# A change to a kernel

A Trainium2 kernel in raw Bass. Each change is traced through the code before it is run; then its result is given, and at the end why.

## The inputs

The reference program's inputs, by name, type and shape:

~~~text
x: float32 [2, 1024, 256]
cond_256: float32 [2, 64]
mask_SxS_bk1: bool [1024, 1024]
L0_cond_rms_w: float32 [256]
L0_cond_wg_W: float32 [256, 8]
L0_cond_wg_b: float32 [8]
L0_cond_gg_W: float32 [64, 8]
L0_cond_gg_b: float32 [8]
L0_cond_W1: float32 [8, 256, 512]
L0_cond_b1: float32 [8, 512]
L0_cond_W2: float32 [8, 512, 512]
L0_cond_b2: float32 [8, 512]
L0_cond_W3: float32 [8, 512, 256]
L0_cond_b3: float32 [8, 256]
L0_attn_Wqkv: float32 [256, 768]
L0_attn_bqkv: float32 [768]
L0_attn_Wg: float32 [256, 682]
L0_attn_bg: float32 [682]
L0_attn_Wu: float32 [256, 682]
L0_attn_bu: float32 [682]
L0_attn_Wd: float32 [682, 256]
L0_attn_bd: float32 [256]
L0_attn_g1: float32 [256]
L0_attn_b1: float32 [256]
L0_attn_g2: float32 [256]
L0_attn_b2: float32 [256]
L0_cond2_Wq: float32 [256, 256]
L0_cond2_Wk: float32 [256, 256]
L0_cond2_Wv: float32 [256, 256]
L0_cond2_Wo: float32 [256, 256]
L0_cond2_rms_scale: float32 [256]
L0_cond2_Wc: float32 [512, 64]
L0_cond2_bc: float32 [512]
L0_ffn_gate_w: float32 [16, 256]
L0_ffn_w_gate: float32 [16, 256, 128]
L0_ffn_w_up: float32 [16, 256, 128]
L0_ffn_w_down: float32 [16, 128, 256]
L0_ffn_sw_gate: float32 [256, 128]
L0_ffn_sw_up: float32 [256, 128]
L0_ffn_sw_down: float32 [128, 256]
~~~

## The kernel

This version passes the check below. Parts that the changes do not touch are left out, as marked.

~~~python
from contextlib import ExitStack
import concourse.bass as bass
from concourse import mybir
ALU = mybir.AluOpType
ACT = mybir.ActivationFunctionType
F32 = mybir.dt.float32
F32R = mybir.dt.float32r
BF16 = mybir.dt.bfloat16
I32 = mybir.dt.int32
U32 = mybir.dt.uint32
U8 = mybir.dt.uint8
AX = mybir.AxisListType
P = 128
GT = 512
ET = 256
PASSES = ((0, 0), (0, 1), (1, 0))
MASKED = -1e30
class Chain:
    def __init__(self, eng, sem):
        self.eng, self.sem, self.base, self.k = eng, sem, 0, 0
    def on(self, eng):
        self.eng = eng
        return self
    def link(self, ins):
        self.k += 1
        ins.then_inc(self.sem, 1)
        self.eng.wait_ge(self.sem, self.base + self.k)
def adaln_block(nc, d, out):
    T, D = d["x"].shape
    B = d["cond"].shape[0]
    S = T // B
    C = d["cond"].shape[1]
    NT, KC, G = T // P, D // P, T // GT
    TG = GT // P
    NB = NT // B
    E1, _, M1 = d["W1"].shape
    MC = M1 // P
    F = d["Wg"].shape[1]
    FC = -(-F // P)
    FR = F - (FC - 1) * P
    E2, _, H2 = d["w_gate"].shape
    HD = 16
    NH = D // HD
    HC = NH // KC
    VW = HD + 2
    LW = D + 2
    QT = S // P
    with ExitStack() as ctx:
        def sem(name):
            return ctx.enter_context(nc.semaphore(name))
        def sb(name, shape, dt=F32):
            return ctx.enter_context(nc.sbuf_tensor(name, shape, dt))
        psum = ctx.enter_context(nc.psum_tensor("psum", [P, 8, GT], F32))
# ... lines 54 to 59 left out
        TILES = 2 * T // ET + 2 * (E1 - 2) + 2
        LONG = (TILES + T // ET) * ET
        x_rows = nc.dram_tensor("x_rows", [LONG, D], F32, kind="Internal").ap()
        y_rows = nc.dram_tensor("y_rows", [LONG, D], F32, kind="Internal").ap()
# ... lines 64 to 75 left out
                def _(pe):
                    for u in range(KC * G):
                        k, g = u % KC, u // KC
                        if u >= 4:
                            pe.wait_ge(lo_done, n0 + u - 3)
                        for j in range(TG):
                            t = pe.transpose(ps[u % 4][:, j * P:(j + 1) * P],
                                             src[:, g * TG + j, k * P:(k + 1) * P], ident[:, :])
                        t.then_inc(turned, 1)
                @block.scalar
                def _(act):
                    for u in range(KC * G):
                        k, g = u % KC, u // KC
                        act.wait_ge(turned, n0 + u + 1)
                        act.activation(act_hi[:, k, g * GT:(g + 1) * GT], ps[u % 4][:, :],
                                       ACT.Copy).then_inc(hi_done, 1)
                @block.vector
                def _(dve):
                    for u in range(KC * G):
                        k, g = u % KC, u // KC
                        sl = slice(g * GT, (g + 1) * GT)
                        dve.wait_ge(hi_done, n0 + u + 1)
                        dve.tensor_tensor(act_lo[:, k, sl], ps[u % 4][:, :], act_hi[:, k, sl],
                                          ALU.subtract).then_inc(lo_done, 1)
        def norm_rows(chain, act_req, act_ack, n_done, var_ap, tmp, eps, scale=1.0):
            chain.link(chain.eng.tensor_scalar(tmp, var_ap, scale, eps, ALU.mult, ALU.add))
            chain.eng.tensor_copy(tmp, tmp).then_inc(act_req, 1)
            chain.eng.wait_ge(act_ack, n_done)
            chain.link(chain.eng.reciprocal(tmp, tmp))
        def stage_gate1():
            loaded, tok_in, w_in = [sem(f"g1_xT{g}") for g in range(G)], sem("g1_x"), sem("g1_w")
# ... lines 107 to 112 left out
            with ExitStack() as st:
                def sbl(name, shape, dt=F32):
                    return st.enter_context(nc.sbuf_tensor(name, shape, dt))
# ... lines 116 to 141 left out
                def _(sp):
# ... lines 143 to 151 left out
                    sp.wait_ge(idn, 8)
                    rows = x_rows[0:TILES * ET, :].rearrange("(p n) d -> p n d", p=P)
                    part = TILES * ET // P // 4
                    for n in range(4):
                        sp.dma_start(rows[:, n * part:(n + 1) * part, :],
                                     zero[:, :].unsqueeze(1).to_broadcast([P, part, D])).then_inc(filled, 16)
                @block.gpsimd
                def _(pool):
# ... lines 160 to 179 left out
                    for i in range(NT):
                        for n in range(2):
                            pool.indirect_dma_start(
                                out=x_rows, out_offset=bass.IndirectOffsetOnAxis(ap=place[:, i, n:n + 1], axis=0),
                                in_=xk[:, i, :], in_offset=None).then_inc(scattered, 16)
                    pool.wait_ge(scattered, 16 * 2 * NT)
                @block.scalar
                def _(act):
                    act.dma_start(xk[:, :, :], x_tok).then_inc(tok_in, 16)
                    act.wait_ge(tok_in, 16)
                    for i in range(NT):
                        if i:
                            act.wait_ge(sq, i)
                        act.activation(junk[:, :], xk[:, i, :], ACT.Square,
                                       accum_out=ss[:, i:i + 1]).then_inc(sq, 1)
                    act.wait_ge(root_in, 1)
                    act.activation(r[:, :], r[:, :], ACT.Sqrt).then_inc(root, 1)
                    act.wait_ge(ein, 1)
                    act.activation(w8[:, :, :], z[:, :, :], ACT.Exp).then_inc(eout, 1)
# ... lines 199 to 220 left out
                    ch.link(dve.tensor_tensor(z[:, :, :], ps[0][:, 0:NT * E1].rearrange("p (i e) -> p i e", i=NT),
                                              r[:, :].unsqueeze(2).to_broadcast([P, NT, E1]), ALU.mult))
                    for b in range(B):
                        ch.link(dve.tensor_tensor(z[:, b * NB:(b + 1) * NB, :], z[:, b * NB:(b + 1) * NB, :],
                                                  bb[:, b, :].unsqueeze(1).to_broadcast([P, NB, E1]), ALU.add))
                    ch.link(dve.tensor_reduce(mx[:, :], z[:, :, :], AX.X, ALU.max))
                    dve.tensor_tensor(z[:, :, :], z[:, :, :], mx[:, :].unsqueeze(2).to_broadcast([P, NT, E1]),
                                      ALU.subtract).then_inc(ein, 1)
                    dve.wait_ge(eout, 1)
                    ch.link(dve.tensor_reduce(sm[:, :], w8[:, :, :], AX.X, ALU.add))
                    ch.link(dve.reciprocal(sm[:, :], sm[:, :]))
                    ch.link(dve.tensor_tensor(w8[:, :, :], w8[:, :, :],
                                              sm[:, :].unsqueeze(2).to_broadcast([P, NT, E1]), ALU.mult))
                    for i in range(NT):
                        last = dve.max(top[:, i, :], w8[:, i, :])
                    ch.link(last)
                    for i in range(NT):
                        last = dve.max_index(idx[:, i, :], top[:, i, :], w8[:, i, :])
                    ch.link(last)
                    ch.link(dve.tensor_copy(idf[:, :, :], idx[:, :, :]))
                    dve.wait_ge(idn, 3)
                    dve.wait_ge(idn, 10)
                    for n in range(2):
                        ch.link(dve.tensor_tensor(oh[n][:, :, :], io[:, :].unsqueeze(1).to_broadcast([P, NT, E1]),
                                                  idf[:, :, n:n + 1].to_broadcast([P, NT, E1]), ALU.is_equal))
                    ch.link(dve.tensor_tensor(sel[:, :, :], oh[0][:, :, :], oh[1][:, :, :], ALU.add))
                    dve.tensor_reduce(selsum[:, :], sel[:, :, :].rearrange("p i e -> p e i"), AX.X,
                                      ALU.add).then_inc(selected, 1)
                    dve.wait_ge(ranked, 1)
                    ch.link(dve.tensor_copy(cnt[:, :], ps[2][:, NT * E1:(NT + 1) * E1]))
                    ch.link(dve.tensor_tensor(cmp_[:, :, :], cnt[:, :].unsqueeze(2).to_broadcast([P, E1, T // ET]),
                                              thr[:, :].unsqueeze(1).to_broadcast([P, E1, T // ET]), ALU.is_gt))
                    ch.link(dve.tensor_reduce(nt[:, :], cmp_[:, :, :], AX.X, ALU.add))
                    ch.link(dve.tensor_scalar(nt[:, :], nt[:, :], 2.0, None, ALU.max))
                    ch.link(dve.tensor_tensor(tri8[:, :, :], tri8[:, :, :],
                                              nt[:, :].unsqueeze(1).to_broadcast([P, E1, E1]), ALU.mult))
                    ch.link(dve.tensor_reduce(bt[:, :], tri8[:, :, :], AX.X, ALU.add))
                    ch.link(dve.tensor_copy(tiles[:, 0, :], nt[:, :]))
                    ch.link(dve.tensor_copy(tiles[:, 1, :], bt[:, :]))
                    ch.link(dve.tensor_reduce(sm[:, 0:1], nt[:, :], AX.X, ALU.add))
                    ch.link(dve.tensor_scalar(tiles[:, 2, 0:1], sm[:, 0:1], -1.0, float(LONG // ET - 1),
                                              ALU.mult, ALU.add))
                    ch.link(dve.tensor_scalar(bt[:, :], bt[:, :], float(ET), float(ET), ALU.mult, ALU.add))
                    ch.link(dve.tensor_tensor(pos[:, :, :], ps[2][:, 0:NT * E1].rearrange("p (i e) -> p i e", i=NT),
                                              bt[:, :].unsqueeze(1).to_broadcast([P, NT, E1]), ALU.add))
                    for n in range(2):
                        ch.link(dve.tensor_tensor(oh[n][:, :, :], oh[n][:, :, :], pos[:, :, :], ALU.mult))
                        ch.link(dve.tensor_reduce(pf[:, :, n], oh[n][:, :, :], AX.X, ALU.add))
                    dve.tensor_copy(place[:, :, :], pf[:, :, :]).then_inc(placed, 1)
                @block.tensor
                def _(pe):
                    pe.wait_ge(wready, 2)
                    for b in range(B):
                        last = pe.matmul(ps[1][:, b * E1:(b + 1) * E1], cTb[:, b, :], gg[:, :], start=True, stop=True)
                    last.then_inc(cbias, 1)
                    w2 = (wgh, wgl)
                    for i in range(NT):
                        if i % TG == 0:
                            pe.wait_ge(asplit, i // TG + 1)
                        for n, (k, (a, b)) in enumerate((k, p) for k in range(KC) for p in PASSES):
                            last = pe.matmul(ps[0][:, i * E1:(i + 1) * E1], actT[a][:, k, i * P:(i + 1) * P],
                                             w2[b][:, k, :], start=n == 0, stop=n == 3 * KC - 1)
                    last.then_inc(logit, 1)
                    pe.wait_ge(selected, 1)
                    pe.matmul(ps[2][:, 0:NT * E1], tri[:, :], sel[:, :, :].rearrange("p i e -> p (i e)"),
                              start=True, stop=False)
                    for k in range(1, NT):
                        pe.matmul(ps[2][:, k * E1:NT * E1], ones[:, :],
                                  sel[:, 0:NT - k, :].rearrange("p i e -> p (i e)"), start=False, stop=k == NT - 1)
                    pe.matmul(ps[2][:, NT * E1:(NT + 1) * E1], ones[:, :], selsum[:, :],
                              start=False, stop=True, skip_group_check=True).then_inc(ranked, 1)
        def stage_experts1():
            win, wsp = [sem(f"e1_win{n}") for n in range(3)], sem("e1_wsplit")
            wch = sem("e1_dve")
            xin, xturned, xhi, xsp = sem("e1_xin"), sem("e1_xturned"), sem("e1_xhi"), sem("e1_xsplit")
            h_ps, evac, h_hi, h_s = sem("e1_hps"), sem("e1_evac"), sem("e1_hhi"), sem("e1_hsplit")
            o_ps, o_add, stored, zeroed = sem("e1_ops"), sem("e1_oadd"), sem("e1_stored"), sem("e1_zeroed")
            unused = sem("e1_unused")
            O2, O3 = KC * M1, KC * M1 + MC * M1
            NW = O3 + MC * D
            PARTS = ((0, O2, KC), (O2, O3, MC), (O3, NW, MC))
            CH = 2 * MC
            CP = CH // 2
            TT = ET // P
            assert TT * D == GT and 2 * ET == GT and KC * ET == GT
            with ExitStack() as st:
                def sbl(name, shape, dt=F32):
                    return st.enter_context(nc.sbuf_tensor(name, shape, dt))
                raw = sbl("e1_raw", [P, NW])
                w = [[sbl(f"e1_w{p}{h}", [P, NW], F32R) for h in "hl"] for p in range(2)]
                h1 = [sbl(f"e1_h1{h}", [P, MC, ET], F32R) for h in "hl"]
                h2 = [sbl(f"e1_h2{h}", [P, MC, ET], F32R) for h in "hl"]
                u = sbl("e1_u", [P, CP, 2, ET])
                xg, xs = sbl("e1_xg", [P, TT, D]), [sbl(f"e1_xs{h}", [P, KC, ET], F32R) for h in "hl"]
                yo, nobody = sbl("e1_yo", [P, TT, D]), sbl("e1_nobody", [P, TT, D])
                rawb, bias = sbl("e1_rawb", [P, 2, MC]), sbl("e1_bias", [P, 2, 2, MC])
                rawb3, bias3 = sbl("e1_rawb3", [P, D]), sbl("e1_bias3", [P, 2, D])
                block = st.enter_context(nc.Block())
                def experts(eng, between, step):
                    def turn(t, last):
                        for par in range(2):
                            e = bass.ds(2 * t + par, 1)
                            count = eng.value_load(tiles[0:1, 0, e], min_val=2, max_val=T // ET)
                            first = eng.value_load(tiles[0:1, 1, e], min_val=0, max_val=TILES - 3)
                            step(first, par, 1 - par, (t, par, last))
                            between(t, par, last)
                            with eng.Fori(1, count) as i:
                                step(first + i, par, par, None)
                    with eng.Fori(0, E1 // 2 - 1) as t:
                        turn(t, False)
                    turn(E1 // 2 - 1, True)
                    count = eng.value_load(tiles[0:1, 0, E1 - 1:E1], min_val=2, max_val=T // ET)
                    first = eng.value_load(tiles[0:1, 1, E1 - 1:E1], min_val=0, max_val=TILES - 3)
                    return first + count
                rows = lambda v, n: v.rearrange("(n j p) d -> p n j d", p=P, j=TT)[:, bass.ds(n, 1), :, :]
                tile4 = lambda v: v[:, :, :].unsqueeze(1)
                @block.sync
                def _(sp):
                    def load_weights(e):
                        for n, (name, (o, o_end, c)) in enumerate(zip(("W1", "W2", "W3"), PARTS)):
                            src = d[name].rearrange("e (c p) n -> p e c n", p=P)[:, bass.ds(e, 1), :, :]
                            sp.dma_start(raw[:, o:o_end].rearrange("p (a c n) -> p a c n", a=1, c=c),
                                         src).then_inc(win[n], 16)
                            if n == 0:
                                for m in range(2):
                                    sp.dma_start(rawb[:, m:m + 1, :],
                                                 d[f"b{m + 1}_cols"][:, bass.ds(e, 1), :]).then_inc(win[n], 16)
                            if n == 2:
                                sp.dma_start(rawb3[:, :], d["b3"].rearrange("e d -> (e d)")[bass.ds(e * D, D)]
                                             .partition_broadcast(P)).then_inc(win[n], 16)
                    def load_rows(n):
                        sp.dma_start(tile4(xg), rows(x_rows, n)).then_inc(xin, 16)
                    def store_rows(n):
                        sp.wait_ge(o_add, n + 2)
                        sp.dma_start(rows(y_rows, n), tile4(yo)).then_inc(stored, 16)
                    def step(n, par, par3, _):
                        sp.wait_ge(xturned, n + 1)
                        load_rows(n + 2)
                        store_rows(n)
                    def between(t, par, last):
                        if last:
                            return
                        e = 2 * t + par
                        sp.wait_ge(wsp, 3 * (e + 2))
                        load_weights(e + 2)
                    load_weights(0)
                    load_rows(1)
                    sp.wait_ge(wsp, 3)
                    load_weights(1)
                    n = experts(sp, between, step)
                    store_rows(n)
                @block.tensor
                def _(pe):
                    def turn_rows(n):
                        pe.wait_ge(xin, (n + 1) * 16)
                        for k in range(KC):
                            for j in range(TT):
                                last = pe.transpose(ps[5][:, k * ET + j * P:k * ET + (j + 1) * P],
                                                    xg[:, j, k * P:(k + 1) * P], ident[:, :])
                        last.then_inc(xturned, 1)
                    def hidden(wt, o, kc, src, n, half):
                        for m in range(MC):
                            c = half * MC + m
                            if m % 2 == 0:
                                pe.wait_ge(evac, n * CH + c + 2)
                            bank = ps[c // 2][:, (c % 2) * ET:(c % 2 + 1) * ET]
                            for k in range(kc):
                                if half and m == 0 and k % 2 == 0:
                                    pe.wait_ge(h_s, (n + 1) * CP + k // 2 + 1)
                                for i, (a, b) in enumerate(PASSES):
                                    last = pe.matmul(bank, wt[a][:, o + k * M1 + m * P:o + k * M1 + (m + 1) * P],
                                                     src[b][:, k, :], start=k + i == 0, stop=k == kc - 1 and i == 2)
                            last.then_inc(h_ps, 1)
                    def layer3(wt, n):
                        pe.wait_ge(h_s, (n + 1) * CP)
                        pe.wait_ge(o_add, n + 1)
                        for j in range(TT):
                            for i, (k, (a, b)) in enumerate((k, p) for k in range(MC) for p in PASSES):
                                last = pe.matmul(ps[4][:, j * D:(j + 1) * D], h2[a][:, k, j * P:(j + 1) * P],
                                                 wt[b][:, O3 + k * D:O3 + (k + 1) * D],
                                                 start=i == 0, stop=i == 3 * MC - 1)
                        last.then_inc(o_ps, 1)
                    def step(n, par, par3, at):
                        if at is not None:
                            pe.wait_ge(wsp, (2 * at[0] + at[1] + 1) * 3)
                        pe.wait_ge(xsp, n + 1)
                        hidden(w[par], 0, KC, xs, n, 0)
                        layer3(w[par3], n)
                        turn_rows(n + 1)
                        hidden(w[par], O2, MC, h1, n, 1)
                    turn_rows(0)
                    pe.wait_ge(zeroed, 5)
                    n = experts(pe, lambda *_: None, step)
                    layer3(w[1], n)
                @block.scalar
                def _(act):
                    act.nop().then_inc(evac, CH)
                    def rows_hi(n):
                        act.wait_ge(xturned, n + 1)
                        act.activation(xs[0][:, :, :], ps[5][:, :].rearrange("p (k t) -> p k t", k=KC),
                                       ACT.Copy).then_inc(xhi, 1)
                    def step(n, par, par3, at):
                        if at is not None:
                            act.wait_ge(wsp, (2 * at[0] + at[1] + 1) * 3)
                        for c in range(CH):
                            if c == MC:
                                rows_hi(n + 1)
                            if c % 2 == 0:
                                act.wait_ge(h_ps, n * CH + c + 2)
                                act.wait_ge(h_s, n * CP + c // 2 + 1)
                            act.activation(u[:, c // 2, c % 2, :], ps[c // 2][:, (c % 2) * ET:(c % 2 + 1) * ET],
                                           ACT.Relu, bias=bias[:, par, c // MC, c % MC:c % MC + 1]).then_inc(evac, 1)
                    rows_hi(0)
                    experts(act, lambda *_: None, step)
                @block.gpsimd
                def _(pool):
                    for v in (h2[0][:, :, :], h2[1][:, :, :], w[1][0][:, O3:NW], w[1][1][:, O3:NW]):
                        pool.memset(v.bitcast(F32), 0.0).then_inc(zeroed, 1)
                    pool.memset(bias3[:, 1, :], 0.0).then_inc(zeroed, 1)
                    pool.nop().then_inc(h_s, CP)
                    pool.memset(nobody[:, :, :], 0.0).then_inc(zeroed, 1)
                    pool.wait_ge(zeroed, 6)
                    count = pool.value_load(tiles[0:1, 0, E1 - 1:E1], min_val=2, max_val=T // ET)
                    first = pool.value_load(tiles[0:1, 1, E1 - 1:E1], min_val=0, max_val=TILES - 3)
                    with pool.Fori(first + count + 1, LONG // ET) as n:
                        pool.dma_start(rows(y_rows, n), tile4(nobody)).then_inc(unused, 16)
                    def step(n, par, par3, _):
                        for c in range(CP):
                            h = (h1, h2)[c // (CP // 2)]
                            k = 2 * (c % (CP // 2))
                            pool.wait_ge(h_hi, n * CP + c + 1)
                            pool.tensor_tensor(h[1][:, k:k + 2, :], u[:, c, :, :], h[0][:, k:k + 2, :],
                                               ALU.subtract).then_inc(h_s, 1)
                    n = experts(pool, lambda *_: None, step)
                    left = pool.value_load(tiles[0:1, 2, 0:1], min_val=1, max_val=LONG // ET)
                    pool.wait_ge(unused, left * 16)
                    pool.wait_ge(stored, n * 16 + 32)
                @block.vector
                def _(dve):
                    ch = Chain(dve, wch)
                    dve.nop().then_inc(o_add, 1)
                    dve.nop().then_inc(stored, 16)
                    def split_weights(par, e, n):
                        o, o_end, _ = PARTS[n]
                        dve.wait_ge(win[n], (e + 1) * (48, 16, 32)[n])
                        if n == 0:
                            ch.link(dve.tensor_copy(bias[:, par, :, :], rawb[:, :, :]))
                        if n == 2:
                            ch.link(dve.tensor_copy(bias3[:, par, :], rawb3[:, :]))
                        ch.link(dve.tensor_copy(w[par][0][:, o:o_end], raw[:, o:o_end]))
                        dve.tensor_tensor(w[par][1][:, o:o_end], raw[:, o:o_end], w[par][0][:, o:o_end],
                                          ALU.subtract).then_inc(wsp, 1)
                    def rows_lo(n):
                        dve.wait_ge(xhi, n + 1)
                        dve.tensor_tensor(xs[1][:, :, :], ps[5][:, :].rearrange("p (k t) -> p k t", k=KC),
                                          xs[0][:, :, :], ALU.subtract).then_inc(xsp, 1)
                    def hi(n, c):
                        h = (h1, h2)[c // (CP // 2)]
                        k = 2 * (c % (CP // 2))
                        dve.wait_ge(evac, (n + 1) * CH + 2 * c + 2)
                        dve.tensor_copy(h[0][:, k:k + 2, :], u[:, c, :, :]).then_inc(h_hi, 1)
                    def output(n, par3):
                        dve.wait_ge(o_ps, n + 1)
                        dve.wait_ge(stored, (n + 1) * 16)
                        dve.tensor_tensor(yo[:, :, :], ps[4][:, :].rearrange("p (j d) -> p j d", j=TT),
                                          bias3[:, par3, :].unsqueeze(1).to_broadcast([P, TT, D]),
                                          ALU.add).then_inc(o_add, 1)
                    def step(n, par, par3, at):
                        def next_weights(part):
                            if at is not None and not (at[2] and at[1]):
                                if part == 0:
                                    ch.base, ch.k = before + (2 * at[0] + at[1]) * 5, 0
                                split_weights(1 - par, 2 * at[0] + at[1] + 1, part)
                        for c in range(CP // 2):
                            hi(n, c)
                        next_weights(0)
                        output(n, par3)
                        rows_lo(n + 1)
                        next_weights(1)
                        for c in range(CP // 2, CP):
                            hi(n, c)
                        next_weights(2)
                    for n in range(3):
                        split_weights(0, 0, n)
                    before = ch.k
                    rows_lo(0)
                    dve.wait_ge(zeroed, 5)
                    n = experts(dve, lambda *_: None, step)
                    output(n, 1)
        def stage_combine():
            gathered, added = [sem(f"co_in{g}") for g in range(G)], sem("co_add")
            with ExitStack() as st:
                two = st.enter_context(nc.sbuf_tensor("co_two", [P, NT, 2, D], F32))
                block = st.enter_context(nc.Block())
                @block.gpsimd
                def _(pool):
                    for i in range(NT):
                        for n in range(2):
                            pool.indirect_dma_start(
                                out=two[:, i, n, :], out_offset=None, in_=y_rows,
                                in_offset=bass.IndirectOffsetOnAxis(ap=place[:, i, n:n + 1], axis=0))\
                                .then_inc(gathered[i // TG], 16)
                @block.vector
                def _(dve):
                    for g in range(G):
                        dve.wait_ge(gathered[g], 16 * 2 * TG)
                        for i in range(g * TG, (g + 1) * TG):
                            dve.tensor_scalar(y[:, i, :], two[:, i, 0, :], top2[:, i, 0:1], None,
                                              ALU.mult).then_inc(added, 1)
                        dve.wait_ge(added, (g + 1) * TG)
                        for i in range(g * TG, (g + 1) * TG):
                            dve.scalar_tensor_tensor(out=y[:, i, :], in0=two[:, i, 1, :], scalar=top2[:, i, 1:2],
                                                     in1=y[:, i, :], op0=ALU.mult, op1=ALU.add)
        def weights_split(dve, ch, pairs, done):
            for raw, hi, lo in pairs:
                ch.link(dve.tensor_copy(hi, raw))
                dve.tensor_tensor(lo, raw, hi, ALU.subtract).then_inc(done, 1)
        def stage_linear_attention():
            kvh = [ctx.enter_context(nc.sbuf_tensor(f"la_kv{h}", [P, B, KC, LW], F32R)) for h in "hl"]
            w_in, wsp = sem("la_win"), sem("la_wsplit")
            qps, qu, qm, qe = sem("la_qps"), sem("la_qu"), sem("la_qm"), sem("la_qe")
            kps, kt, ke, ks = sem("la_kps"), sem("la_kt"), sem("la_ke"), sem("la_ks")
            kvps, kvs, ones = sem("la_kvps"), sem("la_kvs"), sem("la_ones")
            with ExitStack() as st:
                def sbl(name, shape, dt=F32):
                    return st.enter_context(nc.sbuf_tensor(name, shape, dt))
                raw = sbl("la_raw", [P, KC, 3 * D])
# ... lines 548 to 553 left out
                NQ = KC * G
                @block.sync
                def _(sp):
                    sp.dma_start(raw[:, :, :], d["Wqkv"].rearrange("(k p) n -> p k n", p=P)).then_inc(w_in, 16)
                    sp.dma_start(bq[:, :], d["bq_cols"]).then_inc(w_in, 16)
                    sp.dma_start(bkv[:, :], d["bqkv"][D:3 * D].partition_broadcast(P)).then_inc(w_in, 16)
# ... lines 560 to 570 left out
                    def project(i):
                        if i >= 2:
                            pe.wait_ge(kt, i - 1)
                        for n, (k, (a, b)) in enumerate((k, p) for k in range(KC) for p in PASSES):
                            last = pe.matmul(ps[2 + i % 2][:, :], actT[a][:, k, i * P:(i + 1) * P],
                                             w[b][:, k, D:3 * D], start=n == 0, stop=n == 3 * KC - 1)
                        last.then_inc(kps, 1)
# ... lines 578 to 606 left out
                def _(pool):
                    for p_ in range(2):
                        pool.memset(kt_s[p_][0][:, 2 * D:2 * D + 2].bitcast(F32), 0.0).then_inc(ones, 1)
                        pool.memset(kt_s[p_][1][:, 2 * D:2 * D + 2].bitcast(F32), 0.0).then_inc(ones, 1)
                    pool.wait_ge(ones, 4)
                    for p_ in range(2):
                        pool.memset(kt_s[p_][0][:, 2 * D:2 * D + 1].bitcast(F32), 1.0).then_inc(ones, 1)
# ... lines 614 to 668 left out
        def stage_linear_out(kvh):
            nps, nuse = sem("lo_ps"), sem("lo_used")
            req, ack, gin = sem("lo_req"), sem("lo_ack"), sem("lo_gin")
            with ExitStack() as st:
                def sbl(name, shape, dt=F32):
                    return st.enter_context(nc.sbuf_tensor(name, shape, dt))
# ... lines 675 to 679 left out
                def _(sp):
                    for n, name in enumerate(("g1", "be1")):
                        sp.dma_start(gb[:, n, :], d[name].partition_broadcast(P)).then_inc(gin, 16)
                @block.tensor
                def _(pe):
                    for i in range(NT):
                        if i >= 4:
                            pe.wait_ge(nuse, i - 3)
                        for n, (c, (a, b)) in enumerate((c, p) for c in range(KC) for p in PASSES):
                            last = pe.matmul(ps[i % 4][:, 0:LW], qp[a][:, c, i * P:(i + 1) * P],
                                             kvh[b][:, i // NB, c, :], start=n == 0, stop=n == 3 * KC - 1)
                        last.then_inc(nps, 1)
                @block.scalar
                def _(act):
                    act.wait_ge(req, 1)
                    act.activation(rstd[:, :], rstd[:, :], ACT.Sqrt).then_inc(ack, 1)
                @block.vector
                def _(dve):
                    ch = dve_chain.on(dve)
                    for i in range(NT):
                        dve.wait_ge(nps, i + 1)
                        ch.link(dve.tensor_scalar(den[:, i:i + 1], ps[i % 4][:, D:D + 1], 1e-6, None, ALU.add))
                        ch.link(dve.reciprocal(den[:, i:i + 1], den[:, i:i + 1]))
                        dve.scalar_tensor_tensor(out=y[:, i, :], in0=ps[i % 4][:, 0:D], scalar=den[:, i:i + 1],
                                                 in1=y[:, i, :], op0=ALU.mult, op1=ALU.add).then_inc(nuse, 1)
                    dve.wait_ge(nuse, NT)
                    dve.wait_ge(gin, 32)
                    layer_norm(ch, dve, (req, ack), y, stats, mv, rstd, gb, 1)
        def stage_feed_forward():
# ... lines 709 to 713 left out
            with ExitStack() as st:
                def sbl(name, shape, dt=F32):
                    return st.enter_context(nc.sbuf_tensor(name, shape, dt))
# ... lines 717 to 745 left out
                    def up(s):
                        g, m = s // FC, s % FC
                        for v, (wt, bank) in enumerate(((wg, ps[s % 2]), (wu, ps[2 + s % 2]))):
                            if s == 0:
                                pe.wait_ge(wsp, v + 1)
                            if s >= 2:
                                pe.wait_ge((sil, h32d)[v], s - 1)
                            for n, (k, (a, b)) in enumerate((k, p) for k in range(KC) for p in PASSES):
                                last = pe.matmul(bank[:, :], wt[a][:, k, m * P:(m + 1) * P],
                                                 actT[b][:, k, g * GT:(g + 1) * GT], start=n == 0,
                                                 stop=n == 3 * KC - 1)
                            last.then_inc(hps, 1)
                    def down(g):
                        if g == 0:
                            pe.wait_ge(wsp, 4)
                        pe.wait_ge(hsp, (g + 1) * FC)
                        for j in range(TG):
                            i = g * TG + j
                            if i >= 4:
                                pe.wait_ge(used, i - 3)
                            for n, (m, (a, b)) in enumerate((m, p) for m in range(FC) for p in PASSES):
                                last = pe.matmul(ps[4 + j][:, 0:D], hh[a][:, m, j * P:(j + 1) * P],
                                                 wd[b][:, m, :], start=n == 0, stop=n == 3 * FC - 1)
                            last.then_inc(ops, 1)
# ... lines 770 to 777 left out
                def _(act):
                    act.wait_ge(gin, 16 * 7)
                    for s in range(G * FC):
                        m = s % FC
                        act.wait_ge(hps, 2 * s + 1)
                        if s >= 2:
                            act.wait_ge(h32d, s - 1)
                        act.activation(sl_sb[:, s % 2, :], ps[s % 2][:, :], ACT.Silu,
                                       bias=bg[:, m:m + 1]).then_inc(sil, 1)
                    act.wait_ge(req, 1)
                    act.activation(rstd[:, :], rstd[:, :], ACT.Sqrt).then_inc(ack, 1)
                @block.gpsimd
                def _(pool):
                    pool.memset(bg[:, FC - 1:FC], 0.0).then_inc(padded, 1)
                    pool.memset(bu[:, FC - 1:FC], 0.0).then_inc(padded, 1)
                    for s in range(G * FC):
                        m = s % FC
                        pool.wait_ge(hhi, s + 1)
                        pool.tensor_tensor(hh[1][:, m, :], h32[:, s % 2, :], hh[0][:, m, :],
                                           ALU.subtract).then_inc(hsp, 1)
# ... lines 798 to 830 left out
                    def add(g):
                        for j in range(TG):
                            i = g * TG + j
                            dve.wait_ge(ops, i + 1)
                            dve.tensor_tensor(y[:, i, :], ps[4 + j][:, 0:D], y[:, i, :], ALU.add).then_inc(used, 1)
# ... lines 836 to 841 left out
        def stage_residual():
            xin, radd = [sem(f"re_x{g}") for g in range(G)], sem("re_add")
            with ExitStack() as st:
                xk = st.enter_context(nc.sbuf_tensor("re_xtok", [P, NT, D], F32))
                block = st.enter_context(nc.Block())
                @block.sync
                def _(sp):
                    for g in range(G):
                        sp.dma_start(xk[:, g * TG:(g + 1) * TG, :], x_tok[:, g * TG:(g + 1) * TG, :]).then_inc(xin[g], 16)
                @block.vector
                def _(dve):
                    for g in range(G):
                        sl = slice(g * TG, (g + 1) * TG)
                        dve.wait_ge(xin[g], 16)
                        dve.tensor_tensor(y[:, sl, :], y[:, sl, :], xk[:, sl, :], ALU.add).then_inc(radd, 1)
        def stage_project(kT, v_tok, n_live, live_at, mbias, pen, onesb, identb):
# ... lines 858 to 860 left out
            with ExitStack() as st:
                def sbl(name, shape, dt=F32):
                    return st.enter_context(nc.sbuf_tensor(name, shape, dt))
# ... lines 864 to 874 left out
                def _(sp):
                    for n, name in enumerate(("WqT", "WkT", "WvT")):
                        sp.dma_start(raw[:, n, :, :], d[name].rearrange("(k p) n -> p k n", p=P)).then_inc(w_in, 16)
                    sp.dma_start(m32[:, :, :], d["mask"].rearrange("(q p) t -> p q t", p=P)).then_inc(m_in, 16)
                @block.gpsimd
                def _(pool):
                    pool.memset(one[:, :], 1.0).then_inc(cset, 1)
                    pool.iota(rank[:, :], pattern=[[1, QT]], base=0, channel_multiplier=0,
                              allow_small_or_imprecise_dtypes=True).then_inc(cset, 1)
# ... lines 884 to 910 left out
                def _(act):
                    for u in range(2 * KC * G):
                        m, g = u // G % KC, u % G
                        dst = (qp, kT)[u // (KC * G)][0]
                        act.wait_ge(qps, u + 1)
                        act.activation(dst[:, m, g * GT:(g + 1) * GT], ps[u % 4][:, :], ACT.Copy).then_inc(qhi, 1)
                    for i in range(NT):
                        act.wait_ge(vps, i + 1)
                        act.activation(v_tok[:, i, :], ps[4 + i % 3][:, 0:D], ACT.Copy).then_inc(vev, 1)
# ... lines 920 to 956 left out
        def stage_attention(kT, v_tok, n_live, live_at, mbias, pen, identb):
# ... lines 958 to 961 left out
            with ExitStack() as st:
                def sbl(name, shape, dt=F32):
                    return st.enter_context(nc.sbuf_tensor(name, shape, dt))
# ... lines 965 to 970 left out
                NP = HC * P
# ... lines 972 to 978 left out
                NSTEP = QT * KC
                NS = B * NSTEP
                HB = GT // P
                SCALE = float(HD) ** -0.5
# ... lines 983 to 985 left out
                hs = lambda c: slice(c * HC, (c + 1) * HC)
                def key_tile(eng, part, b, c, jt):
                    return eng.tensor_tensor(
                        kb[part][:, b, c, :, :],
                        kT[part][:, c, bass.ds(b * S + jt * P, P)].unsqueeze(1).to_broadcast([P, HC, P]),
                        hm[:, :].unsqueeze(2).to_broadcast([P, HC, P]), ALU.mult)
# ... lines 992 to 1014 left out
                    def turn_over(j, s):
                        step = j * NS + s
                        pe.wait_ge(pex, step + 1)
                        pe.wait_ge(ptev, step + 1)
                        for h in range(HC):
                            last = pe.transpose(ptb[:, h, :], pn[:, s % 2, h * P:(h + 1) * P], ident[:, :])
                        last.then_inc(ptps, 1)
                    def values(j, s):
                        b, u, c = at(s)
                        step = j * NS + s
                        pe.wait_ge(ptev, step + 2)
                        pe.wait_ge(added, step + NS - 1)
                        for h in range(HC):
                            last = pe.matmul(ps[6 + s % 2][:, h * (HD + 1):(h + 1) * (HD + 1)],
                                             pT[:, s % 2, h, :], vb[:, b, c * HC + h, :],
                                             start=True, stop=True)
                        last.then_inc(pvps, 1)
# ... lines 1032 to 1045 left out
                    def exponentials(j, s):
                        step = j * NS + s
                        act.wait_ge(moved, step + NS + 1)
                        act.wait_ge(sub, step + 3)
                        act.activation(pn[:, s % 2, :], pn[:, s % 2, :], ACT.Exp, scale=SCALE).then_inc(pex, 1)
# ... lines 1051 to 1073 left out
                    def scale(j, s):
                        b, u, c = at(s)
                        step = j * NS + s
                        pool.wait_ge(pex, step + 1)
                        pool.wait_ge(added, step + 1)
                        pool.tensor_tensor(acc[:, b, u, hs(c), :], acc[:, b, u, hs(c), :],
                                           pn[:, s % 2, NP:NP + HC].unsqueeze(2).to_broadcast([P, HC, HD + 1]),
                                           ALU.mult).then_inc(scaled, 1)
                    def factor(j, s):
                        b, u, c = at(s)
                        step = j * NS + s
                        pool.wait_ge(mnew, step + 1)
                        pool.wait_ge(scaled, step + 1)
                        pool.wait_ge(moved, step + 1)
                        pool.tensor_tensor(pn[:, s % 2, NP:NP + HC], mx[:, b, u, hs(c)], mn[:, s % 2, :],
                                           ALU.subtract).then_inc(diff, 1)
                        pool.wait_ge(diff, step + 1)
                        pool.tensor_copy(mx[:, b, u, hs(c)], mn[:, s % 2, :]).then_inc(moved, 1)
# ... lines 1092 to 1107 left out
                def _(dve):
# ... lines 1109 to 1112 left out
                    LAG = 4
                    def add(j, s):
                        b, u, c = at(s)
                        step = j * NS + s
                        dve.wait_ge(scaled, step + 3)
                        dve.wait_ge(pvps, step + 1)
                        dve.tensor_tensor(acc[:, b, u, hs(c), :],
                                          ps[6 + s % 2][:, 0:HC * (HD + 1)].rearrange("p (h e) -> p h e", e=HD + 1),
                                          acc[:, b, u, hs(c), :], ALU.add).then_inc(added, 1)
# ... lines 1122 to 1159 left out
        def stage_condition(xc, comb, E2):
            names = ("win", "wsp", "cin", "sil", "csb", "mod", "ops", "used", "sq", "req", "ack")
            w_in, wsp, cin, sil, csb, modp, ops, used, sq, req, ack = (sem(f"cd_{x}") for x in names)
            with ExitStack() as st:
                def sbl(name, shape, dt=F32):
                    return st.enter_context(nc.sbuf_tensor(name, shape, dt))
# ... lines 1166 to 1175 left out
                def _(sp):
                    sp.dma_start(raw[:, :, :], d["WoT"].rearrange("(k p) n -> p k n", p=P)).then_inc(w_in, 16)
                    sp.dma_start(wc[:, :], d["WcT"]).then_inc(cin, 16)
                    sp.dma_start(cT[:, :], d["condT"]).then_inc(cin, 16)
                    sp.dma_start(bc[:, :], d["bc"].partition_broadcast(P)).then_inc(cin, 16)
                    sp.dma_start(rs[:, :], d["rms_scale"].partition_broadcast(P)).then_inc(cin, 16)
                @block.tensor
                def _(pe):
                    pe.wait_ge(csb, 1)
                    for b in range(B):
                        pe.matmul(ps[4 + b][:, :], cb[:, b, :], wc[:, :], start=True, stop=True).then_inc(modp, 1)
                    pe.wait_ge(wsp, 1)
                    for i in range(NT):
                        if i >= 4:
                            pe.wait_ge(used, i - 3)
                        for n, (k, (a, b)) in enumerate((k, p) for k in range(KC) for p in PASSES):
                            last = pe.matmul(ps[i % 4][:, 0:D], actT[a][:, k, i * P:(i + 1) * P],
                                             w[b][:, k, :], start=n == 0, stop=n == 3 * KC - 1)
                        last.then_inc(ops, 1)
                @block.scalar
                def _(act):
                    act.wait_ge(cin, 64)
                    act.activation(cT[:, :], cT[:, :], ACT.Silu).then_inc(sil, 1)
                    for i in range(NT):
                        act.wait_ge(used, i + 1)
                        if i:
                            act.wait_ge(sq, i)
                        act.activation(junk[:, :], xc[:, i, :], ACT.Square, accum_out=ss[:, i:i + 1]).then_inc(sq, 1)
                    act.wait_ge(req, 1)
                    act.activation(r[:, :], r[:, :], ACT.Sqrt).then_inc(ack, 1)
# ... lines 1206 to 1230 left out
        def stage_gate2(xc, comb):
            names = ("gin", "sq", "gate_rows", "gps", "gsp", "lps", "ein", "eout", "isq", "iroot")
            gin, sq, r1, gps, gsp, lps, ein, eout, isq, iroot = (sem(f"g2_{x}") for x in names)
            with ExitStack() as st:
                def sbl(name, shape, dt=F32):
                    return st.enter_context(nc.sbuf_tensor(name, shape, dt))
# ... lines 1237 to 1244 left out
                def _(sp):
                    sp.dma_start(gw[:, :], d["gate_w"]).then_inc(gin, 16)
# ... lines 1247 to 1261 left out
                def _(pe):
                    pe.wait_ge(r1, 1)
                    for k in range(KC):
                        last = pe.transpose(ps[0][:, k * E2:(k + 1) * E2], gw[:, k * P:(k + 1) * P], ident[0:E2, 0:E2])
                    last.then_inc(gps, 1)
                    pe.wait_ge(gsp, 1)
                    for i in range(NT):
                        for n, (k, (a, b)) in enumerate((k, p) for k in range(KC) for p in PASSES):
                            last = pe.matmul(ps[1][:, i * E2:(i + 1) * E2], actT[a][:, k, i * P:(i + 1) * P],
                                             gT[b][:, k, :], start=n == 0, stop=n == 3 * KC - 1)
                    last.then_inc(lps, 1)
# ... lines 1273 to 1304 left out
        def stage_experts2(comb):
# ... lines 1306 to 1308 left out
            LAG = 2
            NE = E2 + 1
            NW = 2 * KC * H2 + D
            OU, OD = KC * H2, 2 * KC * H2
            SP_ = 2 * G
            HS = 4
            with ExitStack() as st:
                def sbl(name, shape, dt=F32):
                    return st.enter_context(nc.sbuf_tensor(name, shape, dt))
# ... lines 1318 to 1324 left out
                    def load(e, slot):
                        for name, o, c, n in (("w_gate", 0, KC, H2), ("w_up", OU, KC, H2), ("w_down", OD, 1, D)):
                            src = d[name].rearrange("e (c p) n -> p e c n", p=P)[:, bass.ds(e, 1), :, :]
                            sp.dma_start(raw[:, slot, o:o + c * n].rearrange("p (a c n) -> p a c n", a=1, c=c),
                                         src).then_inc(win[slot], 16)
# ... lines 1330 to 1345 left out
                def _(pe):
                    def up(s, step, e):
                        par, g = (s // G) % 2, s % G
                        if g == 0:
                            pe.wait_ge(wsp, e + 1)
                        for v, (o, bank) in enumerate(((0, ps[s % 2]), (OU, ps[2 + s % 2]))):
                            pe.wait_ge((sil, h32d)[v], step + 1)
                            for n, (k, (a, b)) in enumerate((k, p) for k in range(KC) for p in PASSES):
                                last = pe.matmul(bank[:, :], w[par][a][:, o + k * H2:o + (k + 1) * H2],
                                                 actT[b][:, k, g * GT:(g + 1) * GT], start=n == 0,
                                                 stop=n == 3 * KC - 1)
                            last.then_inc(hps, 1)
                    def down(s, step):
                        par = (s // G) % 2
                        pe.wait_ge(hsp, step + 1)
                        for j in range(TG):
                            pe.wait_ge(used, step * TG + j + 1)
                            for n, (a, b) in enumerate(PASSES):
                                last = pe.matmul(ps[4 + j][:, 0:D], hh[a][:, s % HS, j * P:(j + 1) * P],
                                                 w[par][b][:, OD:OD + D], start=n == 0, stop=n == 2)
                            last.then_inc(ops, 1)
# ... lines 1367 to 1372 left out
                    for s in range(G):
                        if s + LAG < G:
                            up(s + LAG, E2 * G + s + LAG, E2)
                        down(s, E2 * G + s)
                def hidden_steps(eng, body):
                    for s in range(LAG):
                        body(s, s, None, 0, False)
                    with eng.Fori(0, E2 // 2 - 1) as t:
                        for s in range(SP_):
                            body(s + LAG, t * SP_ + s + LAG, s, t, False)
                    for s in range(SP_):
                        body(s + LAG, (E2 // 2 - 1) * SP_ + s + LAG, s, E2 // 2 - 1, True)
                    for s in range(G):
                        body(s + LAG if s + LAG < G else None, E2 * G + s + LAG, s, E2 // 2, True)
                @block.scalar
                def _(act):
                    act.nop().then_inc(sil, 2)
                    def body(s, step, *_):
                        if s is None:
                            return
                        act.wait_ge(hps, 2 * step + 1)
                        act.wait_ge(h32d, step + 1)
                        act.activation(sl_sb[:, s % 2, :], ps[s % 2][:, :], ACT.Silu).then_inc(sil, 1)
                    hidden_steps(act, body)
                @block.gpsimd
                def _(pool):
                    def body(s, step, *_):
                        if s is None:
                            return
                        pool.wait_ge(hhi, step + 1)
                        pool.tensor_tensor(hh[1][:, s % HS, :], h32[:, s % 2, :], hh[0][:, s % HS, :],
                                           ALU.subtract).then_inc(hsp, 1)
                    hidden_steps(pool, body)
# ... lines 1406 to 1409 left out
                    def split(par, loads, ch):
                        dve.wait_ge(win[par], 48 * loads)
                        ch.link(dve.tensor_copy(w[par][0][:, :], raw[:, par, :]))
                        dve.tensor_tensor(w[par][1][:, :], raw[:, par, :], w[par][0][:, :], ALU.subtract).then_inc(wsp, 1)
# ... lines 1414 to 1454 left out
        with ExitStack() as st:
            def sbm(name, shape, dt=F32):
                return st.enter_context(nc.sbuf_tensor(name, shape, dt))
# ... lines 1458 to 1469 left out
def kernel(**inputs):
# ... lines 1471 to 1495 left out
    def cols(v):
        return v[:v.size // P * P].reshape(-1, P).T
# ... lines 1498 to 1501 left out
    d = {k[3:]: nc.dram_tensor(k, v.shape, mb.dt.from_np(v.dtype), kind="ExternalInput").ap()
         for k, v in arrays.items()}
    out = nc.dram_tensor("out", d["x"].shape, mb.dt.float32, kind="ExternalOutput").ap()
# ... lines 1505 to 1508 left out
~~~

## The check

Each version is built for the chip and then run in the instruction-level simulator with its race detector on. The run must end, and the outputs must be finite and agree with the reference within bounds. A version can fail by a data race, a semaphore race, a deadlock, NaN or inf, wrong values, a read of memory that it has not written, or a refusal by the build. The simulator fills memory that was never written with NaN and refuses most reads of bytes that still belong to an earlier tile.

## Change 1, to the kernel above

~~~diff
--- before.py
+++ after.py
@@ -332,6 +332,8 @@
                     count = eng.value_load(tiles[0:1, 0, E1 - 1:E1], min_val=2, max_val=T // ET)
                     first = eng.value_load(tiles[0:1, 1, E1 - 1:E1], min_val=0, max_val=TILES - 3)
                     return first + count
+                def load_rows(eng, n):
+                    eng.dma_start(tile4(xg), rows(x_rows, n)).then_inc(xin, 16)
                 rows = lambda v, n: v.rearrange("(n j p) d -> p n j d", p=P, j=TT)[:, bass.ds(n, 1), :, :]
                 tile4 = lambda v: v[:, :, :].unsqueeze(1)
                 @block.sync
@@ -348,14 +350,10 @@
                             if n == 2:
                                 sp.dma_start(rawb3[:, :], d["b3"].rearrange("e d -> (e d)")[bass.ds(e * D, D)]
                                              .partition_broadcast(P)).then_inc(win[n], 16)
-                    def load_rows(n):
-                        sp.dma_start(tile4(xg), rows(x_rows, n)).then_inc(xin, 16)
                     def store_rows(n):
                         sp.wait_ge(o_add, n + 2)
                         sp.dma_start(rows(y_rows, n), tile4(yo)).then_inc(stored, 16)
                     def step(n, par, par3, _):
-                        sp.wait_ge(xturned, n + 1)
-                        load_rows(n + 2)
                         store_rows(n)
                     def between(t, par, last):
                         if last:
@@ -364,7 +362,6 @@
                         sp.wait_ge(wsp, 3 * (e + 2))
                         load_weights(e + 2)
                     load_weights(0)
-                    load_rows(1)
                     sp.wait_ge(wsp, 3)
                     load_weights(1)
                     n = experts(sp, between, step)
@@ -422,6 +419,7 @@
                     def step(n, par, par3, at):
                         if at is not None:
                             act.wait_ge(wsp, (2 * at[0] + at[1] + 1) * 3)
+                        load_rows(act, n + 2)
                         for c in range(CH):
                             if c == MC:
                                 rows_hi(n + 1)
@@ -430,6 +428,7 @@
                                 act.wait_ge(h_s, n * CP + c // 2 + 1)
                             act.activation(u[:, c // 2, c % 2, :], ps[c // 2][:, (c % 2) * ET:(c % 2 + 1) * ET],
                                            ACT.Relu, bias=bias[:, par, c // MC, c % MC:c % MC + 1]).then_inc(evac, 1)
+                    load_rows(act, 1)
                     rows_hi(0)
                     experts(act, lambda *_: None, step)
                 @block.gpsimd
~~~

### Trace

1. The hunks, in order.
   - Hunk 1 adds a stage-level `load_rows(eng, n)`: a DMA of `x_rows` block n into `xg`, with `xin` +16.
   - Hunk 2 deletes SP's own `load_rows`, and from SP's `step` the lines `sp.wait_ge(xturned, n + 1)` and `load_rows(n + 2)`.
   - Hunk 3 deletes SP's `load_rows(1)`.
   - Hunk 4 adds `load_rows(act, n + 2)` in ACT's `step`, after the optional `wsp` wait and before the `c` loop.
   - Hunk 5 adds `load_rows(act, 1)` before `rows_hi(0)`.

2. Names. `load_rows` uses `tile4` and `rows`, which are assigned after the `def`. They are closure names looked up at call time, and both are bound before `@block.scalar`. SP's remaining code no longer calls `load_rows`. This closes.

3. Legality. A plain F32-to-F32 copy from DRAM to SBUF issued by ACT is HWDGE, which the Trainium skill's DMA page allows for SP and ACT alike. The index is now an ACT value: `experts(act, ...)` does `eng.value_load` on ACT, so `first + i + 2` is built from ACT's own registers. Its declared bound is at most TILES-3 + T/ET-1 + 2 = TILES + T/ET - 2, below LONG/ET = TILES + T/ET. In bounds.

4. Does the new load overwrite `xg` while PE still reads it, now that the wait is gone? The readers are the transposes in `turn_rows(n)`, the last of which increments `xturned`.
   - Step 0: ACT ran `rows_hi(0)`, whose first line is `act.wait_ge(xturned, n + 1)`, so `xturned >= 1`. The load of block 2 follows it.
   - Step 1: step 0 ran `rows_hi(1)` at `c == MC`, which waits for `xturned >= 2`. The load of block 3 needs exactly `turn_rows(1)` finished.
   - Middle step n: step n-1 called `rows_hi(n)`, a wait for n+1, the very value of the deleted SP wait.
   - An expert change keeps n consecutive: `first` continues where the previous expert ended, so the chain is unbroken.
   
   The wait and the DMA sit on one issuing sequencer; the DMA page says that semaphore waits happen there before dispatch. The PE page says that matmuls complete in program order, so the last transpose's increment covers the group. Closed by `rows_hi`.

5. Can `xin` be met by the wrong increment? Load 1 raises it to 16 and `turn_rows(0)` waits for 16. Load n+2 brings it to (n+2)*16, and `turn_rows(n+1)` waits for that. Load n+2 is issued only after `xturned >= n+1`, which follows PE's full wait for (n+1)*16. One load is therefore in flight at a time, and the DMA page's warning about two DMAs sharing one semaphore does not apply. With N steps there are N+1 loads, and `turn_rows(0..N)` makes N+1 waits, so the last load has landed before `xg` is released.

6. Is there a cycle, since the load now depends on ACT's progress? At step n PE reaches `turn_rows(n + 1)` after `hidden(..., 0)` and `layer3`. ACT issues load n+2 at the head of step n, after its activations of step n-1. Those need `h_ps` up to n*CH, which PE produces in the second half of step n-1, before step n. In that step PE's second half needs `h_s` from Pool, fed by DVE's `hi` from `evac` of the first half; none of these needs load n+2. The `rows_hi(n)` inside step n-1 needs load n+1, issued at that step's head. At the start, load 1 comes before `rows_hi(0)`, so PE's wait for 16 is met.

7. ACT's `wsp` wait stands before the new load. For expert e it needs 3(e+1). DVE makes those in the first step of expert e-1, through `next_weights`, from weights SP loaded earlier. For expert 0 the three splits precede DVE's `rows_lo(0)`. With `min_val=2` steps per expert, that splitting step never needs expert e's first load. No cycle.

8. Does SP rely on its deleted wait elsewhere? `store_rows` has `sp.wait_ge(o_add, n + 2)`, which follows `output(n)`; DVE's overwrite of `yo` waits for `stored`. `between` has `sp.wait_ge(wsp, 3 * (e + 2))`, so `raw` has been consumed. Neither concerns `xg`.

9. The source: `x_rows` is zero-filled and scattered in the gate stage, whose Pool ends with `pool.wait_ge(scattered, 16 * 2 * NT)`. The reads lie in a later Block, and the same blocks are read, once each. The `filled` wait is among omitted lines, which the diff does not touch.

10. Weighing. The riskiest new access is `load_rows(act, n + 2)` writing `xg` without a wait directly beside it. The wait in `rows_hi(n)`, earlier on the same queue, closes it. Semaphore counts and progress also hold. The forecast is a pass, with less overlap at most.

Verdict before the run: it passes the check (chance of passing: 91 in 100).

### Result

The version passed the check.

## Why change 1 passed

A near version deadlocked:

~~~text
DeadlockException: Deadlock detected!
simulate(): machine quiescent with 16 timeline(s) still parked — deadlock:
  Core 0: PE waits for ACT, ACT waits for PE.
  The program has branches, so an instruction said to be still to come may never run.
  Core 0: PE is stuck at I-913 (Matmult, kernel.py:375): e1_xin (Sem130) is 16 and must be >= 32. ACT I-2134 (DMACopy, kernel.py:336) would add 16, but comes 2 instructions after I-2129, where ACT is stuck; 7 more instructions would add to it.
  Core 0: ACT is stuck at I-2129 (Activation, kernel.py:417): e1_xturned (Sem131) is 1 and must be >= 2. PE I-916 (Matmult, kernel.py:375) would add 1, but comes 3 instructions after I-913
~~~

From that version to this one:

~~~diff
--- before.py
+++ after.py
@@ -420,8 +420,8 @@
                         if at is not None:
                             act.wait_ge(wsp, (2 * at[0] + at[1] + 1) * 3)
+                        load_rows(act, n + 2)
                         for c in range(CH):
                             if c == MC:
                                 rows_hi(n + 1)
-                                load_rows(act, n + 2)
                             if c % 2 == 0:
                                 act.wait_ge(h_ps, n * CH + c + 2)
~~~

Moving the load to ACT's queue leaves two orders to hold. The first is the overwrite of `xg`: the deleted `sp.wait_ge(xturned, n + 1)` returns as the wait inside `rows_hi(n)`, which ACT runs in step n-1, or before the loop for n = 0. It asks for the same n+1. On the issuing sequencer that wait comes before the DMA, as the Trainium skill's page on DMA bandwidth and descriptors states for semaphore waits.

The second is progress. In step n PE's `turn_rows(n + 1)` waits for `xin` at (n+2)*16, which only `load_rows(act, n + 2)` completes. ACT's `rows_hi(n + 1)` in that step waits for `xturned` at n+2, which only those transposes complete. So the load must stand ahead of `rows_hi(n + 1)` on ACT. At the head of `step` it does.

The near version put it just after that call. With n = 0 the message shows the cycle: PE at I-913 has `e1_xin` 16 and needs 32; ACT at I-2129 has `e1_xturned` 1 and needs 2; the DMA I-2134 that would add 16 comes after I-2129. The rule, from the code and the message: an in-order queue cannot wait for work that needs its own later load. The simulator reported that cycle; it was not run on a chip.

The trace in hindsight. The forecast was right. Step 6 decided it, by placing load n+2 at the head of ACT's step, with nothing before it on that queue needing that load; step 4 closed the overwrite of `xg`. Recounted: 16 then (n+2)*16 for `xin`, n+1 for the carried wait, N+1 loads against N+1 waits, and the index bound TILES + T/ET - 2 all agree with the code. Step 6 leaves out ACT's `h_s` wait, which asks only for Pool's work of the previous step, so its conclusion stands. Step 9 touches the omitted `filled` wait and says so. The run settles the build and the simulator's doubts about races and deadlock, not the chip's behaviour.

To carry over. When a load moves to the queue of an engine that also waits for the consumer of that load, check both that an earlier wait there frees the buffer and that the load is issued before the wait that needs its data.
